# A change to a kernel

A Trainium2 kernel in raw Bass. Each change is traced through the code before it is run; then its result is given, and at the end why.

## The inputs

From the reference program:

~~~python
kernel_name = 'mk_lm_tower_d4_tok_ids512_r4_7ccc0a'
~~~

The reference program's inputs, by name, type and shape:

~~~text
x: int32 [8, 512]
L0_tok_conv_w: float32 [128, 8000, 3]
L0_attn_W_q: float32 [128, 128]
L0_attn_W_k: float32 [128, 128]
L0_attn_W_v: float32 [512, 128]
L0_attn_W_out: float32 [128, 512]
L0_ffn_gfc1_w: float32 [128, 128]
L0_ffn_gfc1_b: float32 [128]
L0_ffn_gfc2_w: float32 [8, 128]
L0_ffn_gfc2_b: float32 [8]
L0_ffn_W1: float32 [512, 128]
L0_ffn_b1: float32 [512]
L0_ffn_W2: float32 [128, 512]
L0_ffn_b2: float32 [128]
L0_ffn_ln_g: float32 [128]
L0_ffn_ln_b: float32 [128]
L0_ffn_tv_W1: float32 [8, 512, 128]
L0_ffn_tv_b1: float32 [8, 512]
L0_ffn_tv_W2: float32 [8, 128, 512]
L0_ffn_tv_b2: float32 [8, 128]
L0_ffn_tv_ln_g: float32 [8, 128]
L0_ffn_tv_ln_b: float32 [8, 128]
L1_attn_W_Q: float32 [128, 128]
L1_attn_W_K: float32 [128, 128]
L1_attn_W_V: float32 [128, 128]
L1_attn_W_G: float32 [128, 128]
L1_attn_W_O: float32 [128, 128]
L1_attn_gn_weight: float32 [128]
L1_attn_gn_bias: float32 [128]
L1_ffn_gate_weight: float32 [1, 128, 8]
L1_ffn_experts: float32 [8, 128, 128]
L2_attn_Wx: float32 [128, 64]
L2_attn_Wt: float32 [128, 64]
L2_attn_bt: float32 [64]
L2_attn_Wa: float32 [64, 1]
L2_attn_ba: float32 [1]
L2_ffn_router_w: float32 [8, 128]
L2_ffn_w_gate: float32 [8, 128, 256]
L2_ffn_w_up: float32 [8, 128, 256]
L2_ffn_w_down: float32 [8, 256, 128]
L3_attn_W: float32 [384, 128]
L3_attn_b: float32 [384]
L3_ffn_gate_w: float32 [64, 128]
L3_ffn_w1: float32 [64, 128, 64]
L3_ffn_w3: float32 [64, 128, 64]
L3_ffn_w2: float32 [64, 64, 128]
L3_ffn_sw1: float32 [128, 128]
L3_ffn_sw3: float32 [128, 128]
L3_ffn_sw2: float32 [128, 128]
~~~

## The kernel

This version passes the check below. Parts that the changes do not touch are left out, as marked.

~~~python
import numpy as np
import concourse.bass as bass
from concourse import mybir
from contextlib import ExitStack
F32 = mybir.dt.float32
I32 = mybir.dt.int32
U32 = mybir.dt.uint32
ALU = mybir.AluOpType
ACT = mybir.ActivationFunctionType
AX = mybir.AxisListType
P = 128
B, T, D = 8, 512, 128
NC_ = T // P
NT = B * NC_
# ... lines 15 to 17 left out
VOCAB, TAPS = 8000, 3
PAIRS = B // 2
LN_EPS = 1e-5
CE, CH, CAP = 64, 64, 256
ROUTE_SCALE = 2.5
class Layer(ExitStack):
    def __init__(self, nc):
        super().__init__()
        self.nc, self.sems = nc, []
    def semaphore(self, name):
        self.sems.append(self.nc.alloc_semaphore(name))
        return self.sems[-1]
    def sb(self, name, shape, dtype=F32):
        return self.enter_context(self.nc.sbuf_tensor(name, shape, dtype))
    def end(self):
        self.close()
        self.nc.clear_and_free_semaphores(self.sems)
        self.nc.all_engine_barrier()
class Signal:
    def __init__(self, ctx, nc, name, per=0):
        self.sem = ctx.semaphore(name)
        self.per = per
    def at(self, i, k):
        return i * self.per + k
def shape_constants():
    p = np.arange(P)
    t = np.arange(T)
    head = p // DH
    decay = np.log(1.0 - 2.0 ** (-5.0 - head.astype(np.float64)))
    shift = (p[:, None] + 1 == p[None, :])
    edge = (p[:, None] == P - 1) & (p[None, :] == 0)
    out = {
        "ident": np.eye(P),
        "prev": shift, "prev_edge": edge,
        "next": shift.T, "next_edge": edge.T,
        "causal": p[:, None] <= p[None, :],
        "same_head": head[:, None] == head[None, :],
        "head_col": head[:, None] == np.arange(NH)[None, :],
        "pair_mask": head[:, None] % 2 == (p // DV)[None, :],
        "parity": head[:, None] % 2 == np.arange(2)[None, :],
        "ones": np.ones((P, T)),
        "decay_q0": np.where(head[:, None] % 2 == 0, np.exp(decay[:, None] * t) / np.sqrt(float(DH)), 0.0),
        "decay_q1": np.where(head[:, None] % 2 == 1, np.exp(decay[:, None] * t) / np.sqrt(float(DH)), 0.0),
        "center": np.eye(P) - (head[:, None] == head[None, :]) / float(DH),
        "decay_k": np.exp(-decay[:, None] * t),
    }
    return {k: np.ascontiguousarray(v, dtype=np.float32) for k, v in out.items()}
class Memory:
    def __init__(self, ctx, nc, dram):
# ... lines 67 to 73 stand in the diff
    def sb(self, name, shape, dtype=F32):
        return self.ctx.enter_context(self.nc.sbuf_tensor(name, shape, dtype))
    def place(self, layer, name, at):
        self.w[name] = at
        self.loaded[name] = layer.semaphore(f"placed_{name}")
        return at, self.loaded[name], self.dram[name]
    def load(self, layer, name):
        src = self.dram[name]
        self.load_log.append(name)
        t = layer.enter_context(self.nc.sbuf_tensor(f"w_{name}_{len(self.load_log)}", list(src.shape), src.dtype))
        s = layer.semaphore(f"loaded_{name}_{len(self.load_log)}")
        self.w[name] = t
        self.loaded[name] = s
        return t, s, src
def part(view, c):
    return view[c].rearrange("p o d -> p (o d)") if isinstance(view, list) else view[:, c, :]
class Norm:
    def __init__(self, ctx, nc, m, tag, slots=(0, 1), tiles=NC_):
        self.nc, self.m, self.tiles = nc, m, tiles
        self.slots = slots
        n = len(slots)
        self.step = Signal(ctx, nc, tag + "_norm_step", 2 * n)
        self.var = Signal(ctx, nc, tag + "_norm_var", n)
        self.root = Signal(ctx, nc, tag + "_norm_root", n)
        self.ready = Signal(ctx, nc, tag + "_norm_ready", n)
    def vector_stats(self, dve, i, src):
        nc, m = self.nc, self.m
        for k, s in enumerate(self.slots):
            for c in range(self.tiles):
                last = nc.vector.bn_stats(m.nstat[s][:, c, :], part(src[k], c))
            last.then_inc(self.step.sem, 1)
    def vector_aggr(self, dve, i):
        nc, m, n = self.nc, self.m, len(self.slots)
        for k, s in enumerate(self.slots):
            dve.wait_ge(self.step.sem, self.step.at(i, k + 1))
            nc.vector.memset(m.fence[:, s:s + 1], 0.0)
            for c in range(self.tiles):
                last = nc.vector.bn_aggr(m.nmv[s][:, c, :], m.nstat[s][:, c, :])
            last.then_inc(self.step.sem, 1)
        for k, s in enumerate(self.slots):
            dve.wait_ge(self.step.sem, self.step.at(i, n + k + 1))
            nc.vector.tensor_scalar(m.nrstd[s][:, 0:self.tiles], m.nmv[s][:, 0:self.tiles, 1], LN_EPS, None, ALU.add).then_inc(self.var.sem, 1)
    def vector_scale(self, dve, i, src, out):
        nc, m = self.nc, self.m
        for k, s in enumerate(self.slots):
            dve.wait_ge(self.root.sem, self.root.at(i, k + 1))
            for c in range(self.tiles):
                last = nc.vector.tensor_scalar(out[k][:, c, :], part(src[k], c), m.nmv[s][:, c, 0:1],
                                               m.nrstd[s][:, c:c + 1], ALU.subtract, ALU.mult)
            last.then_inc(self.ready.sem, 1)
    def pair(self, i):
# ... lines 125 to 134 left out
def conv_attention_and_modulated_ffn(ctx, nc, m):
    S = range(2)
# ... lines 137 to 146 left out
    ids = m.sb("ids", [P, NT], I32)
# ... lines 148 to 150 left out
    rows = m.big[:, 0:NT * TAPS * D].rearrange("p (n k) -> p n k", n=NT)
# ... lines 152 to 158 left out
    ST = [m.ST[s][:, 0, 0:NS * P] for s in S]
    QP = lambda i, s: m.KM[s][:, 2 * (i % 2):2 * (i % 2) + 2, :].rearrange("p b t -> p (b t)")
    OT = [m.KM[s][:, 4:8, :] for s in S]
    A = [m.big[:, k * 4 * T:(k + 1) * 4 * T].rearrange("p (u c a t) -> p u c a t", u=4, c=2, a=2) for k in range(2)]
    v_even = ctx.sb("la_v", [P, 2, NC_, NH * DV])
    V = lambda i, s: m.big[:, (16 + 4 * s) * T:(20 + 4 * s) * T].rearrange("p (c n) -> p c n", c=NC_) if i % 2 else v_even[:, s, :, :]
# ... lines 165 to 171 left out
    UNITS = [(s, pair, half) for s in S for pair in range(NP) for half in range(2)]
# ... lines 173 to 190 left out
    HH = [m.big[:, (16 + 4 * s) * T:(20 + 4 * s) * T].rearrange("p (g n) -> p g n", g=G4) for s in S]
# ... lines 192 to 208 left out
    with nc.Block() as block:
        @block.sync
        def _(sp):
# ... lines 212 to 214 left out
            sp.dma_start(m.queues[0:CE * CAP, :].rearrange("(n p r) d -> p n (r d)", p=P, r=4),
                         m.zeros[:, :].rearrange("p (o x) -> p o x", o=1).broadcast_to([P, CE * CAP // T, T])).then_inc(m.queues_zero, 16)
# ... lines 217 to 229 left out
        def _(pool):
            pool.dma_start(ids[:, :], m.dram["ids"]).then_inc(ids_in.sem, 16)
            pool.wait_ge(ids_in.sem, 16)
            for n in range(NT):
# ... lines 234 to 246 left out
            for i in range(PAIRS):
                hs = norm.pair(i)
# ... lines 249 to 255 left out
        def _(dve):
# ... lines 257 to 262 left out
            def normed(i):
# ... lines 264 to 266 left out
                norm.vector(dve, i, norm.pair(i), XN)
# ... lines 268 to 304 left out
            def masks(i, us):
                for u in us:
                    s, pair, half = UNITS[u]
                    dve.wait_ge(sc_ps.sem, sc_ps.at(i, u + 1))
                    grp = 2 * s + pair
# ... lines 310 to 316 left out
            def residual(i):
                hs = norm.pair(i)
# ... lines 319 to 321 left out
            def gate_stats(i):
                dve.wait_ge(h_sb.sem, h_sb.at(i, 2))
                norm_g.vector_stats(dve, i, norm.pair(i))
                norm_g.vector_aggr(dve, i)
            def gate_norm(i):
                if i:
                    dve.wait_ge(gh_sb.sem, gh_sb.at(i - 1, 2))
                norm_g.vector_scale(dve, i, norm.pair(i), XG)
# ... lines 330 to 358 left out
            def inputs(i):
# ... lines 360 to 366 left out
                hs, res = norm.pair(i), RES(i)
# ... lines 368 to 377 left out
            def output(i):
                res = RES(i)
                for s in S:
# ... lines 381 to 383 left out
                    if i == 2 and s == 0:
                        dve.wait_ge(mh_sb.sem, mh_sb.at(0, 2))
                        norm_r.vector_stats(dve, 0, norm_r.pair(0))
                        norm_r.vector_aggr(dve, 0)
                    if i == 3 and s == 0:
                        dve.wait_ge(mh_sb.sem, mh_sb.at(2, 2))
                        norm_r.vector_scale(dve, 0, norm_r.pair(0), XN)
# ... lines 391 to 393 left out
            def scaled(i):
                hs, res = norm.pair(i), RES(i)
# ... lines 396 to 473 left out
        def _(act):
# ... lines 475 to 501 left out
            def outputs(i, s, pair):
                act.wait_ge(av_ps.sem, av_ps.at(i, 2 * s + pair + 1))
                if i:
                    act.wait_ge(y_ps.sem, y_ps.at(i - 1, s + 1))
                for x in range(2):
                    last = nc.scalar.copy(OT[s][:, 2 * pair + x, :], OB[x][:, :])
# ... lines 508 to 557 left out
        def _(pe):
# ... lines 559 to 616 left out
            def scores(i, us):
                for u in us:
                    s, pair, half = UNITS[u]
# ... lines 620 to 626 left out
                    for c in range(2):
                        for x in range(2):
                            r = 32 * (2 * pair + x)
# ... lines 630 to 633 left out
            def attend(i, s, pair):
                pe.wait_ge(a_sb.sem, a_sb.at(i, 8 * s + 4 * pair + 4))
                pe.wait_ge(st_sb.sem, st_sb.at(i, 4 + s + 1))
                if s == 0 and pair == 0:
                    if i:
                        pe.wait_ge(h_sb.sem, h_sb.at(i - 1, 2))
                else:
                    pe.wait_ge(ot_sb.sem, ot_sb.at(i, 2 * s + pair))
                for x in range(2):
                    g = 2 * pair + x
                    for c in range(NC_):
                        for par in range(2):
                            hd = 2 * g + par
                            nc.tensor.matmul(OB[x][DV * par:DV * par + DV, c * P:(c + 1) * P], V(i, s)[:, c, hd * DV:(hd + 1) * DV],
                                             A[(2 * s + pair) % 2][:, 2 * x + c // 2, c % 2, par, :], start=c == 0, stop=c == 0, skip_group_check=True)
                for c in range(1, NC_):
                    for x in range(2):
                        r = 32 * (2 * pair + x)
# ... lines 652 to 830 left out
def retention_and_balanced_experts(ctx, nc, m):
    S = range(2)
# ... lines 833 to 839 left out
    A = [m.big[:, s * 8 * T:(s + 1) * 8 * T].rearrange("p (u c a t) -> p u c a t", u=8, c=2, a=2) for s in S]
    VP = [[m.big[:, (16 + 2 * s + par) * T:(17 + 2 * s + par) * T].rearrange("p (c n) -> p c n", c=NC_) for par in range(2)] for s in S]
    V = [m.big[:, (20 + s) * T:(21 + s) * T].rearrange("p (c n) -> p c n", c=NC_) for s in S]
    Y, SQ = [m.big[:, (22 + s) * T:(23 + s) * T] for s in S], [m.ST[s][:, 1, :] for s in S]
    ST = [m.ST[s][:, 0, :] for s in S]
# ... lines 845 to 854 left out
    sq_sb, y_sb, var_ps, var_sb, root, rstd, wide_ps = (sig("sq_sb", 2), sig("y_sb", 2), sig("var_ps", 2), sig("var_sb", 2), sig("root", 1),
# ... lines 856 to 860 left out
    UNITS = [(s, half, pair) for s in S for half in range(2) for pair in range(2)]
    score_bank = lambda u, x: m.bank[2 * (u % 2) + x]
    N8 = NC_ * NH
    E, M, ITERS, HALVES = 8, T // 8, 8, 2
# ... lines 865 to 891 left out
    o = NT * (D + 1)
    KU0, QU0 = m.big[:, o:o + T], m.big[:, o + PAIRS * T:o + PAIRS * T + T]
    weight = lambda n, e: WT[n // TILES][:, n % NC_ * HE + n // NC_ % HB * E + e:n % NC_ * HE + n // NC_ % HB * E + e + 1]
    by_cb = lambda h: G8[h][:, :].rearrange("p (c b e) -> p c b e", c=NC_, b=HB)
    with nc.Block() as block:
# ... lines 897 to 927 left out
        def _(dve):
# ... lines 929 to 944 left out
            def masks(i, us):
                for u in us:
                    s, half, pair = UNITS[u]
                    dve.wait_ge(sc_ps.sem, sc_ps.at(i, u + 1))
                    for x in range(2):
                        nc.vector.tensor_tensor(A[s][:, 2 * (2 * pair + x) + half, :, :, :].rearrange("p c a t -> p (c a) t"),
# ... lines 951 to 953 left out
            def gate_norm(i):
# ... lines 955 to 957 left out
                norm_b.vector(dve, i, norm.pair(i), XB)
# ... lines 959 to 1030 left out
            for i in range(PAIRS):
                hs = norm.pair(i)
                if i + 1 < PAIRS:
                    masks(i, range(len(UNITS)))
                    norm.vector(dve, i, norm.pair(i + 1), XN)
# ... lines 1036 to 1062 left out
                for s in S:
                    dve.wait_ge(wide_ps.sem, wide_ps.at(i, s + 1))
                    nc.vector.tensor_tensor(Y[s], Y[s], OB[s][:, :], ALU.mult).then_inc(gn_sb.sem, 1)
                for s in S:
                    dve.wait_ge(gn_sb.sem, gn_sb.at(i, s + 1))
                    nc.vector.tensor_tensor(Y[s], Y[s], G[s], ALU.add).then_inc(sum_sb.sem, 1)
                if i + 1 == PAIRS:
                    ranked(0, 5)
                for s in S:
                    dve.wait_ge(th_sb.sem, th_sb.at(i, s + 1))
                    nc.vector.scalar_tensor_tensor(TH[s], TH[s], 1.0, Y[s], ALU.add, ALU.mult).then_inc(z_sb.sem, 1)
# ... lines 1074 to 1093 left out
            for k in range(ITERS):
                for part in range(6):
# ... lines 1096 to 1098 left out
                    elif part == 1:
                        dve.wait_ge(out_sb.sem, out_sb.at(2 * NC_ - 1, 1))
                        norm_a.vector_stats(dve, 0, norm.pair(0))
                    elif part == 4:
                        norm_a.vector_aggr(dve, 0)
            for r in range(M // 8):
                ranked(1, r)
                if r == 1:
                    norm_a.vector_scale(dve, 0, norm.pair(0), XN)
# ... lines 1108 to 1119 left out
        def _(act):
# ... lines 1121 to 1158 left out
            for i in range(PAIRS):
                for s in S:
                    act.wait_ge(av_ps.sem, av_ps.at(i, s + 1))
                    nc.scalar.activation(SQ[s], OB[s][:, :], ACT.Square).then_inc(sq_sb.sem, 1)
                    nc.scalar.activation(Y[s], OB[s][:, :], ACT.Copy, scale=w["gn"][:, 0:1]).then_inc(y_sb.sem, 1)
# ... lines 1164 to 1169 left out
                for s in S:
                    act.wait_ge(sum_sb.sem, sum_sb.at(i, s + 1))
                    nc.scalar.activation(TH[s], Y[s], ACT.Tanh, scale=0.5).then_inc(th_sb.sem, 1)
# ... lines 1173 to 1191 left out
        def _(pe):
# ... lines 1193 to 1234 left out
            def scores(i, us):
                for u in us:
                    s, half, pair = UNITS[u]
# ... lines 1238 to 1242 left out
                    for c in range(2):
                        for x in range(2):
                            r = 32 * (2 * pair + x)
# ... lines 1246 to 1268 left out
            def variances(i):
                for s in S:
                    pe.wait_ge(sq_sb.sem, sq_sb.at(i, s + 1))
                    pe.wait_ge(y_sb.sem, y_sb.at(i, s + 1))
# ... lines 1273 to 1413 left out
    def __init__(self, ctx, nc, m, tag, rows, E, per=1):
# ... lines 1415 to 1440 left out
def attention_and_experts(ctx, nc, m):
    S = range(2)
# ... lines 1443 to 1452 left out
    XA = m.big[:, 0:NT * (D + 1)].rearrange("p (n d) -> p n d", d=D + 1)
    o = NT * (D + 1)
    KU = m.big[:, o:o + PAIRS * T]
    QU = m.big[:, o + PAIRS * T:o + 2 * PAIRS * T]
# ... lines 1457 to 1470 left out
    E, H = 8, 256
# ... lines 1472 to 1511 left out
    XC = [m.big[:, B * B * D + B * D + s * T:B * B * D + B * D + (s + 1) * T].rearrange("p (c d) -> p c d", c=NC_) for s in S]
    XCT = [m.t512c[1][:, s, :] for s in S]
    BQ, BK = (m.big[:, B * B * D + k * B * D:B * B * D + (k + 1) * B * D] for k in (2, 3))
# ... lines 1515 to 1518 left out
    with nc.Block() as block:
# ... lines 1520 to 1541 left out
        def _(dve):
# ... lines 1543 to 1630 left out
            def project(i, step):
                if step == 0:
                    norm.vector_stats(dve, i - 1, norm.pair(i))
                    norm.vector_aggr(dve, i - 1)
                if step == 2:
# ... lines 1636 to 1638 left out
                    norm.vector_scale(dve, i - 1, norm.pair(i), XN)
# ... lines 1640 to 1867 left out
def batch_attention(ctx, nc, m):
    S = range(2)
# ... lines 1870 to 1874 left out
    PR = [m.big[:, l * L * D:(l + 1) * L * D] for l in range(L)]
    o = L * L * D
    V = [m.big[:, o + n * L * D:o + (n + 1) * L * D] for n in range(2)]
    QT, KT = m.big[:, o + 2 * L * D:o + 3 * L * D], m.big[:, o + 3 * L * D:o + 4 * L * D]
# ... lines 1879 to 1892 left out
    MX = [m.big[:, s * T:(s + 1) * T].rearrange("p (c d) -> p c d", c=NC_) for s in S]
# ... lines 1894 to 1903 left out
    with nc.Block() as block:
# ... lines 1905 to 1914 left out
        def _(dve):
            def add(c):
                for half in S:
# ... lines 1918 to 1920 left out
                    if c == NC_ - 1 and half == 0:
                        dve.wait_ge(h_sb.sem, h_sb.at(c, 1))
                        norm_m.vector(dve, 0, norm_m.pair(0), MX)
# ... lines 1924 to 2000 left out
        def _(pe):
# ... lines 2002 to 2020 left out
                    if c:
                        pe.wait_ge(q_sb.sem, q_sb.at(c - 1, s + 1))
                    for k in range(NC_):
                        nc.tensor.matmul(VP[s][:, k * P:(k + 1) * P], (XT[s] if c else XC[s])[:, k * P:(k + 1) * P], w["b_w"][:, 2 * D:3 * D],
                                         start=k == 0, stop=False, skip_group_check=True)
                    last = nc.tensor.matmul(VP[s][:, :].rearrange("p (l d) -> p l d", d=D), w["first_row"][:, :],
                                            w["b_b"][:, :].rearrange("p (o d) -> p o d", o=1).broadcast_to([P, NC_, D]), start=False, stop=True,
                                            skip_group_check=True)
                    last.then_inc(v_ps.sem, 1)
            for c in range(NC_):
                for half in S:
                    if c:
                        pe.wait_ge(qk.sem, made(c, 4 * half + 4))
                    if c and half == 0:
                        pe.wait_ge(sh_sb.sem, sh_sb.at(c - 1, 1))
                    for b in S:
                        o = 24 - 16 * half - 8 * b
                        for g in range(4):
                            last = nc.tensor.matmul(SP[32 * g:32 * g + 32, :], w["head_win"][:, o:o + 32],
                                                    QK[4 * half + g].rearrange("p (a b t) -> p a b t", b=2, t=P)[:, :, b, :],
                                                    start=half == 0 and b == 0, stop=half == 1 and b == 1)
                    last.then_inc(sc_ps.sem, 1)
                pe.wait_ge(sh_sb.sem, sh_sb.at(c, 1))
                if c:
                    pe.wait_ge(st.sem, st.at(c - 1, 2))
                for a in range(4):
                    last = nc.tensor.transpose(SPT[:, :].rearrange("p (l a y) -> p a l y", l=L, a=4)[:, a, :, :], SH[:, a * P:(a + 1) * P], w["ident"][:, :])
                last.then_inc(sct_ps.sem, 1)
                if c == 0:
                    values(0)
                if c + 1 < NC_:
                    project(c + 1)
                for half in S:
                    pe.wait_ge(pv.sem, pv.at(c, 4 * half + 4))
                    if c:
                        pe.wait_ge(h_sb.sem, h_sb.at(c - 1, half + 1))
                    every = m.big[:, 4 * half * L * D:4 * (half + 1) * L * D].rearrange("p (l m d) -> p l m d", l=4, m=L)
                    for k in range(L):
                        last = nc.tensor.matmul(OUT[half][:, :].rearrange("p (l d) -> p l d", d=D), w["ident"][:, :], every[:, :, k, :],
                                                start=k == 0, stop=k == L - 1)
                    last.then_inc(sum_ps.sem, 1)
            for s in S:
                pe.wait_ge(norm_m.ready.sem, s + 1)
                for k in range(NC_):
                    last = nc.tensor.transpose(TURN[s][:, k * P:(k + 1) * P], MX[s][:, k, :], w["ident"][:, :])
                last.then_inc(mt_ps.sem, 1)
def capacity_mixture(ctx, nc, m):
    S = range(2)
    w = m.w
# ... lines 2070 to 2076 stand in the diff
    late = [(n, *m.load(ctx, n)) for n in ("iota", "earlier", "spare", "sw1", "sw3", "sw2")]
    sig = named("cr_")
    R8 = 2 * NC_
    R9 = R8 + 1
    XNA = m.big[:, 0:NT * D].rearrange("p (n d) -> p n d", d=D)
    GX = [m.XT, m.t512a]
    area = [m.KM[s][:, :, :].rearrange("p a t -> p (a t)") for s in S]
    ne = lambda v: v.rearrange("p (n e) -> p n e", e=CE)
    en = lambda v: v.rearrange("p (e n) -> p e n", n=R9)
    SC = [area[0][:, p * T:(p + 1) * T] for p in S]
    OH = [ne(area[0][:, (2 + k) * T:(3 + k) * T]) for k in S]
    M, INCL, KEEP = (area[1][:, n * CE * R9:(n + 1) * CE * R9] for n in range(3))
    v8 = ctx.sb("cr_v8", [P, R8, 8])
    i8 = ctx.sb("cr_i8", [P, R8, 8], U32)
    ids, pos, val, slot, alt, part_of = (ctx.sb("cr_" + n, [P, 2, R8]) for n in ("ids", "pos", "val", "slot", "alt", "part"))
    sidx = ctx.sb("cr_sidx", [P, PAIRS, 2 * R8], I32)
    vsum = ctx.sb("cr_vsum", [P, R8])
    norms = [Norm(ctx, nc, m, f"cr{p}", slots=(2 * p, 2 * p + 1)) for p in S]
    B_STEPS, C_STEPS = 8, 12
    gx_ps, gx_sb, lg_ps, sc_sb = sig("xt_ps", 2), sig("xt_sb", 2), sig("lg_ps", 1), sig("sc_sb", 1)
    bst, cst, cu_sb, pos_ps, idx_sb, kept = sig("bst", B_STEPS), sig("cst", C_STEPS), sig("cu_sb", 1), sig("pos_ps", 1), sig("idx_sb", 1), sig("kept", 1)
    scattered, keep_in = sig("scattered", 0), sig("keep_in", 0)
    nth = lambda i: i // 2 - (i % 2 == 0)
    TB = lambda i, s: m.bank[2 * (i % 2) + s]
    LG, COUNT = (lambda i: m.bank[4 + i % 2]), (lambda i: m.bank[6 + i % 2])
    tiles = lambda i, s: XNA[:, (2 * i + s) * NC_:(2 * i + s + 1) * NC_, :]
    sig = named("cs_")
    SG = [m.t512b[s][:, :] for s in S]
    SHARED_G = lambda i, s: (TB(i, 0), LG(i))[s]
    SHARED_U = lambda i, s: (TB(i, 1), COUNT(i))[s]
    SHARED_Y = SHARED_G
    sg_ps, su_ps, sg_sb, s1_sb, s2_sb, sy_ps, sh_sb = (sig(n, 2) for n in ("g_ps", "u_ps", "g_sb", "s1_sb", "s2_sb", "y_ps", "h_sb"))
    sig = named("ce_")
    UN, SLOTS, DEEP, ROOM = CE // 2, 8, 4, 2
    QC = CAP // P
    X = lambda u: m.KM[0][:, u % SLOTS, :]
    Y = lambda u: m.KM[1][:, u % SLOTS, :]
    XT = lambda u: m.XT[u % 2]
    TH = lambda u: m.t512a[u % 2][:, u // 2 % 2 * CAP:(u // 2 % 2 + 1) * CAP]
    AA = lambda u: m.t512b[u % 2][:, u // 2 % 2 * CAP:(u // 2 % 2 + 1) * CAP]
    x_in = [sig(f"x_in{u}", 16) for u in range(SLOTS)]
    y_out = [sig(f"y_out{u}", 16) for u in range(SLOTS)]
    x_free, xt_ps, xt_sb, gu_ps, th_sb, a_sb = (sig(n) for n in ("x_free", "xt_ps", "xt_sb", "gu_ps", "th_sb", "a_sb"))
# ... lines 2120 to 2127 stand in the diff
    BACK = [m.KM[b // 2 % 2][:, 4 * (b % 2):4 * (b % 2) + 2, :].rearrange("p k (c d) -> p k c d", c=NC_) for b in range(4)]
    got = [[sig(f"got{b}_{k}") for k in range(2)] for b in range(B)]
    summed, first, stored = sig("summed"), sig("first"), sig("stored")
    with nc.Block() as block:
        @block.sync
        def _(sp):
            for _, t, sem, src in late:
                sp.dma_start(t[:, :], src).then_inc(sem, 16)
            sp.dma_start(w13[:, :, :].rearrange("p e n -> p (e n)"), m.dram["w13"]).then_inc(w13_in, 16)
            sp.dma_start(w2.rearrange("p q n -> p (q n)"), m.dram["w2_pairs"]).then_inc(w2_in, 16)
            sp.wait_ge(scattered.sem, 16 * 2 * NT)
            for u in range(UN):
                if u >= SLOTS:
                    sp.wait_ge(x_free.sem, u - SLOTS + 1)
                sp.dma_start(nd(X(u)), rows(m.queues, u)).then_inc(x_in[u % SLOTS].sem, 16)
            for b in range(B):
                sp.wait_ge(summed.sem, b + 1)
                sp.dma_start(m.out[b, :, :].rearrange("(c p) d -> p c d", p=P), m.h[:, b * NC_:(b + 1) * NC_, :]).then_inc(stored.sem, 16)
            sp.wait_ge(stored.sem, 16 * B)
        @block.gpsimd
        def _(pool):
            def scatter(i):
                if i:
                    pool.wait_ge(norms[i % 2].ready.sem, norms[i % 2].ready.at(nth(i), 2))
                pool.wait_ge(idx_sb.sem, i + 1)
                for s in S:
                    for c in range(NC_):
                        if i == 0 and s == 0 and c == NC_ - 1:
                            root(3)
                        for k in range(2):
                            q = k * R8 + s * NC_ + c
                            pool.indirect_dma_start(
                                out=m.queues, out_offset=bass.IndirectOffsetOnAxis(ap=sidx[:, i, q:q + 1].bitcast(U32), axis=0),
                                in_=tiles(i, s)[:, c, :], in_offset=None).then_inc(scattered.sem, 16)
            root = lambda i: norms[i % 2].gpsimd(pool, nth(i))
            nc.gpsimd.memset(KEEP, 1.0).then_inc(keep_in.sem, 1)
            pool.wait_ge(keep_in.sem, 1)
            nc.gpsimd.memset(en(KEEP)[:, :, 0:1], 0.0).then_inc(keep_in.sem, 1)
            root(1)
            pool.wait_ge(m.queues_zero, 16)
            root(2)
            for i in range(PAIRS):
                scatter(i)
            for u in range(UN):
                pool.wait_ge(y_sb.sem, u + 1)
                pool.dma_start(rows(m.results, u), nd(Y(u))).then_inc(y_out[u % SLOTS].sem, 16)
            for u in range(SLOTS):
                pool.wait_ge(y_out[u].sem, 16 * UN // SLOTS)
            pool.wait_ge(kept.sem, 2 * PAIRS)
# ... lines 2177 to 2186 left out
        def _(dve):
            def stats(i):
                norms[i % 2].vector_stats(dve, nth(i), norms[i % 2].pair(i))
                norms[i % 2].vector_aggr(dve, nth(i))
            def scale(i):
                norms[i % 2].vector_scale(dve, nth(i), norms[i % 2].pair(i), [tiles(i, s) for s in S])
            def choose(i):
# ... lines 2194 to 2199 left out
                over = lambda v: v.rearrange("p (n o) -> p n o", o=1).broadcast_to([P, R8, CE])
                iota = w["iota"][:, :].rearrange("p (o e) -> p o e", o=1).broadcast_to([P, R8, CE])
# ... lines 2202 to 2221 left out
            def place(i):
# ... lines 2223 to 2235 left out
                link(nc.vector.scalar_tensor_tensor(slot[:, :, :], ids[:, :, :], float(CAP), pos[:, :, :], ALU.mult, ALU.add))
                link(nc.vector.tensor_scalar(val[:, :, :], pos[:, :, :], float(CAP), None, ALU.is_lt))
# ... lines 2238 to 2248 left out
                nc.vector.tensor_copy(idx[:, i, :], place_of[:, i, :]).then_inc(kept.sem, 1)
                dve.wait_ge(idx_sb.sem, i + 1)
            def shared_products(i):
                for s in S:
                    dve.wait_ge(sg_sb.sem, sg_sb.at(i, s + 1))
                    nc.vector.tensor_tensor(SG[s], SG[s], SHARED_G(i, s)[:, :], ALU.mult).then_inc(s1_sb.sem, 1)
                for s in S:
                    dve.wait_ge(s1_sb.sem, s1_sb.at(i, s + 1))
                    dve.wait_ge(su_ps.sem, su_ps.at(i, s + 1))
                    nc.vector.tensor_tensor(SG[s], SG[s], SHARED_U(i, s)[:, :], ALU.mult).then_inc(s2_sb.sem, 1)
            def shared_sum(i):
                for s in S:
                    dve.wait_ge(sy_ps.sem, sy_ps.at(i, s + 1))
                    h = m.h[:, (2 * i + s) * NC_:(2 * i + s + 1) * NC_, :]
                    nc.vector.tensor_tensor(h, SHARED_Y(i, s)[:, :].rearrange("p (c d) -> p c d", c=NC_), h, ALU.add).then_inc(sh_sb.sem, 1)
            def routed_sum(b):
                for k in range(2):
                    dve.wait_ge(got[b][k].sem, 16 * NC_)
                    for c in range(NC_):
                        q = k * R8 + b % 2 * NC_ + c
                        h = m.h[:, b * NC_ + c, :]
                        last = nc.vector.scalar_tensor_tensor(h, BACK[b % 4][:, k, c, :], share[:, b // 2, q:q + 1], h, ALU.mult, ALU.add)
                    last.then_inc((summed if k else first).sem, 1)
                    if k == 0:
                        dve.wait_ge(first.sem, b + 1)
            stats(1)
            dve.wait_ge(m.loaded["iota"], 16)
            dve.wait_ge(keep_in.sem, 2)
            choose(0)
            scale(1)
            stats(2)
            dve.wait_ge(m.loaded["spare"], 16)
            place(0)
            shared_products(0)
            scale(2)
            stats(3)
            shared_sum(0)
            choose(1)
            scale(3)
            place(1)
            for i in range(2, PAIRS):
                choose(i)
                shared_products(i - 1)
                place(i)
                shared_sum(i - 1)
            shared_products(PAIRS - 1)
            shared_sum(PAIRS - 1)
            def last_part(u):
# ... lines 2297 to 2303 stand in the diff
                dve.wait_ge(a_sb.sem, u + 1)
                if u >= DEEP:
                    dve.wait_ge(y_ps.sem, u - DEEP + 1)
                nc.vector.tensor_tensor(AA(u), TH(u), GU(u)[:, CAP:2 * CAP], ALU.mult).then_inc(aa_sb.sem, 1)
                if u >= 2:
                    last_part(u - 2)
            last_part(UN - 2)
            last_part(UN - 1)
            dve.wait_ge(sh_sb.sem, sh_sb.at(PAIRS - 1, 2))
            for b in range(B):
                routed_sum(b)
        @block.scalar
        def _(act):
            def scores(i):
                for s in S if i else ():
                    act.wait_ge(gx_ps.sem, gx_ps.at(i - 1, s + 1))
                    if i >= 2:
                        act.wait_ge(su_ps.sem, su_ps.at(i - 2, s + 1))
                    nc.scalar.copy(GX[i % 2][s][:, :], TB(i, s)[:, :]).then_inc(gx_sb.sem, 1)
                act.wait_ge(lg_ps.sem, i + 1)
                if i >= 2:
                    act.wait_ge(cu_sb.sem, i - 1)
                nc.scalar.activation(SC[i % 2], LG(i)[:, :], ACT.Sigmoid).then_inc(sc_sb.sem, 1)
            def shared_gate(i):
                for s in S:
                    act.wait_ge(sg_ps.sem, sg_ps.at(i, s + 1))
                    if i:
                        act.wait_ge(sy_ps.sem, sy_ps.at(i - 1, s + 1))
                    nc.scalar.activation(SG[s], SHARED_G(i, s)[:, :], ACT.Sigmoid).then_inc(sg_sb.sem, 1)
            scores(0)
            scores(1)
            for i in range(PAIRS):
                shared_gate(i)
                if i + 2 < PAIRS:
                    scores(i + 2)
            act.wait_ge(su_ps.sem, su_ps.at(PAIRS - 1, 2))
            for u in range(UN + 1):
                if u < UN:
                    act.wait_ge(xt_ps.sem, u + 1)
                    if u >= ROOM:
                        act.wait_ge(gu_ps.sem, u - ROOM + 1)
                    nc.scalar.copy(XT(u)[:, :], XP(u)[:, :]).then_inc(xt_sb.sem, 1)
                if u >= 1:
                    v = u - 1
                    act.wait_ge(gu_ps.sem, v + 1)
                    if v >= DEEP:
                        act.wait_ge(aa_sb.sem, v - DEEP + 1)
                    nc.scalar.activation(TH(v), GU(v)[:, 0:CAP], ACT.Tanh, scale=0.5).then_inc(th_sb.sem, 1)
        @block.tensor
        def _(pe):
            def gate(i):
# ... lines 2355 to 2361 left out
                for s in S:
                    if i:
                        pe.wait_ge(gx_sb.sem, gx_sb.at(i - 1, s + 1))
                    for c in range(NC_):
                        n = s * NC_ + c
                        last = nc.tensor.matmul(LG(i)[:, n * CE:(n + 1) * CE], GX[i % 2][s][:, c * P:(c + 1) * P], w["c_gate"][:, :], start=True, stop=True)
# ... lines 2368 to 2373 left out
                nc.tensor.matmul(into, w["earlier"][:, :], en(M)[:, :, 1:R9].rearrange("p e n -> p n e"), start=True, stop=False)
                nc.tensor.matmul(into, w["ones"][:, 0:P], en(INCL)[:, :, 0:R8].rearrange("p e n -> p n e"), start=False, stop=True).then_inc(pos_ps.sem, 1)
            def shared_hidden(i):
                for s in S:
                    if s == 0:
                        if i:
                            pe.wait_ge(gx_sb.sem, gx_sb.at(i - 1, 2))
                    else:
                        pe.wait_ge(sc_sb.sem, i + 1)
                    nc.tensor.matmul(SHARED_G(i, s)[:, :], w["sw1"][:, :], GX[i % 2][s][:, :], start=True, stop=True).then_inc(sg_ps.sem, 1)
                for s in S:
                    if s == 1:
                        pe.wait_ge(cst.sem, cst.at(i, 2))
                    nc.tensor.matmul(SHARED_U(i, s)[:, :], w["sw3"][:, :], GX[i % 2][s][:, :], start=True, stop=True).then_inc(su_ps.sem, 1)
            def shared_out(i):
                for s in S:
                    pe.wait_ge(s2_sb.sem, s2_sb.at(i, s + 1))
                    for c in range(NC_):
                        last = nc.tensor.matmul(SHARED_Y(i, s)[:, c * P:(c + 1) * P], SG[s][:, c * P:(c + 1) * P], w["sw2"][:, :], start=True, stop=True)
                    last.then_inc(sy_ps.sem, 1)
            pe.wait_ge(m.loaded["c_gate"], 16)
            gate(0)
            pe.wait_ge(m.loaded["earlier"], 16)
            count(0)
            gate(1)
            for name in ("sw1", "sw3", "sw2"):
                pe.wait_ge(m.loaded[name], 16)
            shared_hidden(0)
            shared_out(0)
            gate(2)
            count(1)
            for i in range(1, PAIRS - 1):
                shared_hidden(i)
                count(i + 1)
                shared_out(i)
                if i + 2 < PAIRS:
                    gate(i + 2)
            shared_hidden(PAIRS - 1)
            shared_out(PAIRS - 1)
            pe.wait_ge(sh_sb.sem, sh_sb.at(PAIRS - 1, 2))
            pe.wait_ge(w13_in, 16)
            pe.wait_ge(w2_in, 16)
            for u in range(UN + 3):
                if u < UN:
                    pe.wait_ge(x_in[u % SLOTS].sem, 16 * (u // SLOTS + 1))
                    if u >= ROOM:
                        pe.wait_ge(xt_sb.sem, u - ROOM + 1)
                    for n in range(2 * QC):
                        last = nc.tensor.transpose(XP(u)[:, n * P:(n + 1) * P], X(u)[:, n * P:(n + 1) * P], w["ident"][:, :])
                    last.then_inc(xt_ps.sem, 1)
                if 1 <= u <= UN:
                    v = u - 1
                    pe.wait_ge(xt_sb.sem, v + 1)
                    if v >= DEEP:
                        pe.wait_ge(aa_sb.sem, v - DEEP + 1)
                    for k in range(2):
                        for a in range(2):
                            last = nc.tensor.matmul(GU(v)[a * CH:(a + 1) * CH, k * CAP:(k + 1) * CAP], w13[:, 2 * v + a, k * CH:(k + 1) * CH],
                                                    XT(v)[:, a * CAP:(a + 1) * CAP], start=True, stop=True)
                            if k == a == 0:
                                last.then_inc(x_free.sem, 1)
                    last.then_inc(gu_ps.sem, 1)
                if u >= 3:
                    v = u - 3
                    pe.wait_ge(aa_sb.sem, v + 1)
# ... lines 2439 to 2445 stand in the diff
    m.nstat = [m.sb(f"nstat{s}", [P, NC_, 6]) for s in range(4)]
    m.nmv = [m.sb(f"nmv{s}", [P, NC_, 2]) for s in range(4)]
    m.nrstd = [m.sb(f"nrstd{s}", [P, NC_]) for s in range(4)]
    m.fence = m.sb("fence", [P, 4])
    m.pool_fence = m.sb("pool_fence", [P, 2])
    m.minus_half = m.sb("minus_half", [P, 64])
    m.XN = [m.sb(f"XN{s}", [P, NC_, D]) for s in range(2)]
    m.XT = [m.sb(f"XT{s}", [P, T]) for s in range(2)]
    m.t512a = [m.sb(f"t512a{s}", [P, T]) for s in range(2)]
    m.t512b = [m.sb(f"t512b{s}", [P, T]) for s in range(2)]
    m.t512c = [m.sb(f"t512c{s}", [P, 2, T]) for s in range(2)]
    m.KM = [m.sb(f"KM{s}", [P, NH, T]) for s in range(2)]
    m.A = [m.big[:, s * 4 * T:(s + 1) * 4 * T].rearrange("p (a c t) -> p a c t", a=4, c=NC_) for s in range(2)]
    o = 8 * T
    m.V = [m.big[:, o + s * 4 * T:o + (s + 1) * 4 * T].rearrange("p (c n) -> p c n", c=NC_) for s in range(2)]
    o = 16 * T
    m.OT = [m.big[:, o + s * 4 * T:o + (s + 1) * 4 * T].rearrange("p (g n) -> p g n", g=NC_) for s in range(2)]
    m.XNA = m.big[:, 0:8 * T].rearrange("p (n d) -> p n d", d=D)
    m.XTA = m.big[:, 8 * T:16 * T]
    m.KTOK = [m.sb(f"KTOK{s}", [P, 3, D]) for s in range(2)]
    m.ST = [m.sb(f"ST{s}", [P, 3, T]) for s in range(2)]
def build(nc, dram, out, upto=None):
    whole = Layer(nc)
    with whole:
        m = Memory(whole, nc, dram)
        workspace(m)
        m.out = out
        m.queues = nc.dram_tensor("queues", (CE * CAP + 2 * NT * P, D), F32).ap()
        m.results = nc.dram_tensor("results", (CE * CAP, D), F32).ap()
        m.zeros = m.sb("zeros", [P, T])
        m.queues_zero = whole.semaphore("queues_zero")
        m.early = ["ones", "causal", "same_head", "head_col", "wq", "wk", "wv", "wout"]
        with nc.Block() as block:
            @block.gpsimd
            def _(pool):
                nc.gpsimd.memset(m.minus_half[:, :], -0.5)
                nc.gpsimd.memset(m.zeros[:, :], 0.0)
                nc.gpsimd.memset(m.h_more[:, NT:NT + 2 * NC_, :], 0.0)
        for layer in LAYERS[:upto]:
            own = Layer(nc)
            layer(own, nc, m)
            own.end()
        if upto is not None:
            stored = whole.semaphore("stored")
            with nc.Block() as block:
                @block.sync
                def _(sp):
                    sp.dma_start(out.rearrange("b (c p) d -> p (b c) d", p=P), m.h[:, :, :]).then_inc(stored, 16)
                    sp.wait_ge(stored, 16)
LAYERS = [conv_attention_and_modulated_ffn, retention_and_balanced_experts, attention_and_experts,
          batch_attention, capacity_mixture]
def laid_out(inputs):
    a = {k: np.asarray(v) for k, v in inputs.items()}
    row = lambda x: np.ascontiguousarray(x)
    out = dict(shape_constants())
    out["ids"] = row(a["x"].reshape(NT, P).T)
    out["table"] = row(a["L0_tok_conv_w"].transpose(1, 2, 0).reshape(VOCAB, TAPS * D))
# ... lines 2503 to 2505 left out
    out["wout"] = row(a["L0_attn_W_out"].T.reshape(NC_, P, D).transpose(1, 0, 2).reshape(P, NC_ * D))
    E, R = 8, 16
    rep = lambda x: row(np.repeat(x, R, axis=-1))
    spread = lambda x: row(np.concatenate([x[:, None, :], np.zeros((E, R - 1, x.shape[1]), x.dtype)], axis=1).reshape(P, -1))
    out["gfc1"] = row(a["L0_ffn_gfc1_w"].T)
    out["gfc1_b"] = row(a["L0_ffn_gfc1_b"].reshape(P, 1))
    out["gfc2_rep"] = rep(a["L0_ffn_gfc2_w"].T)
    out["gfc2_b"] = rep(a["L0_ffn_gfc2_b"]).reshape(P, 1)
    out["task_b1"] = spread(a["L0_ffn_tv_b1"])
    out["b1"] = row(a["L0_ffn_b1"].reshape(4, P).T)
    tb2 = spread(a["L0_ffn_tv_b2"])
    tb2[1] = a["L0_ffn_b2"]
    out["task_b2"] = tb2
    zeros = np.zeros((P - 1 - E, 2 * D), np.float32)
    out["ln_rows"] = row(np.concatenate([
        np.concatenate([a["L0_ffn_ln_g"], a["L0_ffn_ln_b"]])[None],
        np.concatenate([a["L0_ffn_tv_ln_g"], a["L0_ffn_tv_ln_b"]], axis=1), zeros]))
    coef = np.zeros((P, P), np.float32)
    coef[0], coef[1:1 + E] = 1.0 - 0.03 * E, 0.03
    out["ln_coef"] = coef
    p = np.arange(P)
    out["gate_row"] = row(np.stack([p % R == 0, p == 1], axis=1).astype(np.float32))
    out["gate_pad"] = row(np.concatenate([np.zeros((P, R)), p[:, None] % R == np.arange(R)[None], np.zeros((P, R))], axis=1).astype(np.float32))
    out["task_W1"] = row(a["L0_ffn_tv_W1"].reshape(E, 512, 8, R).transpose(0, 3, 2, 1).reshape(P, 8 * 512))
    out["task_W2"] = row(a["L0_ffn_tv_W2"].reshape(E, D, 4, 8, R).transpose(0, 4, 3, 2, 1).reshape(P, 8 * 4 * D))
    out["W1"] = row(a["L0_ffn_W1"].T)
    out["W2"] = row(a["L0_ffn_W2"].reshape(D, 4, P).transpose(2, 1, 0).reshape(P, 4 * D))
    for n in "QKGO":
        out["r_w" + n.lower()] = row(a["L1_attn_W_" + n])
    out["r_wvt"] = row(a["L1_attn_W_V"].T)
    out["gn"] = row(np.stack([a["L1_attn_gn_weight"], a["L1_attn_gn_bias"]], axis=1))
    out["gate_w"] = row(a["L1_ffn_gate_weight"][0])
    out["experts"] = row(a["L1_ffn_experts"].transpose(1, 0, 2).reshape(D, 8 * D))
    q = np.arange(B * 8)
    later = (p[:, None] // 8 == q[None] // 8) & (p[:, None] > q[None])
    out["later_expert"] = row(later.astype(np.float32))
    wx, wt = a["L2_attn_Wx"], a["L2_attn_Wt"]
    out["a_wx"], out["a_wt"] = row(wx), row(wt)
    out["a_bt"] = row(np.tile(a["L2_attn_bt"], 2).reshape(P, 1))
    wa = np.zeros((P, 62), np.float32)
    wa[0:64, 30], wa[64:128, 31] = a["L2_attn_Wa"][:, 0], a["L2_attn_Wa"][:, 0]
    out["a_wa"] = wa
    out["a_ba"] = row(np.tile(a["L2_attn_ba"], P).reshape(P, 1))
    out["router"] = row(a["L2_ffn_router_w"].T)
    out["ramp"] = row(np.tile(np.arange(64, 0, -1, dtype=np.float32), (P, 1)))
    out["wgu"] = row(np.concatenate([a["L2_ffn_w_gate"], a["L2_ffn_w_up"]], axis=2).transpose(1, 0, 2).reshape(P, -1))
    out["wdown"] = row(a["L2_ffn_w_down"].reshape(8, 2, P, D).transpose(2, 0, 1, 3).reshape(P, -1))
    qkv = lambda x: x.reshape((NH, 3, DH) + x.shape[1:]).swapaxes(0, 1).reshape(x.shape)
    out["b_w"] = row(qkv(a["L3_attn_W"]).T)
    out["b_b"] = row(np.tile(qkv(a["L3_attn_b"])[2 * D:], (P, 1)))
    out["b_col"] = row(qkv(a["L3_attn_b"]).reshape(3, P).T)
    out["first_row"] = np.repeat((p == 0).astype(np.float32)[:, None], P, axis=1)
    out["head_win"] = np.concatenate([np.zeros((P, 24)), p[:, None] // DH == np.arange(NH)[None], np.zeros((P, 24))], axis=1).astype(np.float32)
    out["c_gate"] = row(a["L3_ffn_gate_w"].T)
    out["iota"] = row(np.tile(np.arange(CE, dtype=np.float32), (P, 1)))
    out["earlier"] = row((p[:, None] < p[None, :]).astype(np.float32))
    out["spare"] = row((CE * CAP + np.arange(2 * NT)[None, :] * P + p[:, None]).astype(np.float32))
    for n in ("sw1", "sw3", "sw2"):
# ... lines 2564 to 2573 stand in the diff
    from concourse.bass_utils import run_bass_kernel_spmd
    nc = bacc.Bacc("TRN2", target_bir_lowering=False, num_devices=1)
    arrays, dram = {}, {}
    for name, a in laid_out(inputs).items():
        arrays["in_" + name] = a
        dram[name] = nc.dram_tensor("in_" + name, a.shape, mybir.dt.from_np(a.dtype), kind="ExternalInput").ap()
    out = nc.dram_tensor("out_h", (B, T, D), F32, kind="ExternalOutput").ap()
    build(nc, dram, out)
    r = run_bass_kernel_spmd(nc, [arrays], core_ids=[0])
    return r.results[0]["out_h"]
~~~

## The check

Each version is built for the chip and then run in the instruction-level simulator with its race detector on. The run must end, and the outputs must be finite and agree with the reference within bounds. A version can fail by a data race, a semaphore race, a deadlock, NaN or inf, wrong values, a read of memory that it has not written, or a refusal by the build. The simulator fills memory that was never written with NaN and refuses most reads of bytes that still belong to an earlier tile.

## Change 1, to the kernel above

~~~diff
--- before.py
+++ after.py
@@ -67,7 +67,9 @@
         self.ctx, self.nc, self.dram = ctx, nc, dram
         self.h_more = self.sb("h", [P, NT + 2 * NC_, D])
         self.h = self.h_more[:, 0:NT, :]
-        self.bank = [ctx.enter_context(nc.psum_tensor(f"bank{n}", [P, T], F32)) for n in range(8)]
+        self.bank = [ctx.enter_context(nc.psum_tensor(f"bank{n}", [P, T], F32)) for n in range(6)]
+        self.two_banks = ctx.enter_context(nc.psum_tensor("two_banks", [P, 2, T], F32))
+        self.bank += [self.two_banks[:, n, :] for n in range(2)]
         self.w = {}
         self.loaded = {}
         self.load_log = []
@@ -2070,7 +2072,7 @@
     named = lambda tag: lambda name, per=0: Signal(ctx, nc, tag + name, per)
     w13 = ctx.sb("w13", [P, CE, 2 * CH])
     w13_in, w2_in = ctx.semaphore("loaded_w13"), ctx.semaphore("loaded_w2")
-    w2 = m.big[:, NT * D:NT * D + CE // 2 * 2 * D].rearrange("p (q n) -> p q n", n=2 * D)
+    w2 = m.big[:, NT * D:NT * D + CE // 2 * D].rearrange("p (q n) -> p q n", n=D)
     place_of = ctx.sb("place", [P, PAIRS, 4 * NC_])
     share = ctx.sb("share", [P, PAIRS, 4 * NC_])
     idx = ctx.sb("cc_idx", [P, PAIRS, 4 * NC_], I32)
@@ -2120,8 +2122,7 @@
     aa_sb, y_ps, y_sb = (sig(n) for n in ("aa_sb", "y_ps", "y_sb"))
     XP = lambda u: m.bank[u % 2]
     GU = lambda u: m.bank[2 + u % DEEP]
-    YP = lambda u: m.bank[6 + u % 2]
-    acf = lambda v: v.rearrange("p (a c f) -> p a c f", a=2, c=QC)
+    YP = lambda u: m.two_banks[:, :, u % 2 * CAP:(u % 2 + 1) * CAP]
     rows = lambda t, u: t[u * 2 * CAP:(u + 1) * 2 * CAP, :].rearrange("(a p c) d -> p a (c d)", a=2, c=QC)
     nd = lambda v: v.rearrange("p (a n) -> p a n", a=2)
     sig = named("cc_")
@@ -2297,7 +2298,7 @@
                 dve.wait_ge(y_ps.sem, u + 1)
                 if u >= SLOTS:
                     dve.wait_ge(y_out[u % SLOTS].sem, 16 * (u // SLOTS))
-                nc.vector.tensor_scalar(acf(Y(u)), YP(u)[:, :].rearrange("p (c a f) -> p a c f", a=2, c=QC), 0.5, None, ALU.mult).then_inc(y_sb.sem, 1)
+                nc.vector.tensor_scalar(nd(Y(u)), YP(u), 0.5, None, ALU.mult).then_inc(y_sb.sem, 1)
             for u in range(UN):
                 dve.wait_ge(th_sb.sem, u + 1)
                 nc.vector.scalar_tensor_tensor(TH(u), TH(u), 1.0, GU(u)[:, 0:CAP], ALU.add, ALU.mult).then_inc(a_sb.sem, 1)
@@ -2439,7 +2440,9 @@
                     if v >= ROOM:
                         pe.wait_ge(y_sb.sem, v - ROOM + 1)
                     for c in range(QC):
-                        last = nc.tensor.matmul(YP(v)[:, c * 2 * D:(c + 1) * 2 * D], AA(v)[:, c * P:(c + 1) * P], w2[:, v, :], start=True, stop=True)
+                        for a in range(2):
+                            last = nc.tensor.matmul(YP(v)[:, a, c * D:(c + 1) * D], AA(v)[a * CH:(a + 1) * CH, c * P:(c + 1) * P],
+                                                    w2[a * CH:(a + 1) * CH, v, :], start=True, stop=True)
                     last.then_inc(y_ps.sem, 1)
 def workspace(m):
     m.big = m.sb("big", [P, 12288 + 0])
@@ -2564,10 +2567,7 @@
         out[n] = row(a["L3_ffn_" + n])
     out["w13"] = row(np.concatenate([a["L3_ffn_w1"], a["L3_ffn_w3"]], axis=2).transpose(1, 0, 2).reshape(P, -1))
     w2 = a["L3_ffn_w2"].reshape(CE // 2, 2, CH, D)
-    pairs = np.zeros((2, CH, CE // 2, 2, D), w2.dtype)
-    for e in range(2):
-        pairs[e, :, :, e] = w2[:, e].transpose(1, 0, 2)
-    out["w2_pairs"] = pairs.reshape(P, -1)
+    out["w2_pairs"] = row(w2.transpose(1, 2, 0, 3).reshape(P, -1))
     return out
 def kernel(**inputs):
     import concourse.bacc as bacc
~~~

### Trace

1. The diff, hunk by hunk.
- Hunk 1: `bank6` and `bank7` become one PSUM tensor `two_banks` of shape `[P, 2, T]` fp32; `m.bank[6]` and `m.bank[7]` are its two halves.
- Hunk 2: the `w2` view of `m.big` shrinks from `CE // 2 * 2 * D` to `CE // 2 * D` columns, with `n=D`.
- Hunk 3: `YP(u)` becomes columns `u % 2 * CAP` to `(u % 2 + 1) * CAP` of both banks; `acf` is removed.
- Hunk 4: the VectorE evacuation in `last_part` reads `YP(u)` and writes `nd(Y(u))`; it still increments `y_sb`.
- Hunk 5: each down-projection matmul is split over `a` into two matmuls that contract over `CH` = 64 partitions; `y_ps` stays on the last one.
- Hunk 6: `w2_pairs` loses its zero blocks and is laid out densely.

2. PSUM space and the other users of banks 6 and 7. Six tensors of 512 fp32 take 2 KiB each, and `two_banks` takes 2 × 512 × 4 = 4096 bytes. The total is 6 × 2048 + 4096 = 16384 bytes per partition, as before. The halves `two_banks[:, n, :]` are 2 KiB each, so after six whole banks they fall on banks 6 and 7. `COUNT(i)`, which is `m.bank[6 + i % 2]`, and `SHARED_U(i, 1)` keep a whole bank each. Uses of `m.bank[6]` and `m.bank[7]` in earlier layers lie mostly in lines left out.

3. The layout of `w2`. `w2` on the host has axes (q, e, h, d) = (32, 2, 64, 128). `transpose(1, 2, 0, 3)` gives (e, h, q, d), and `reshape(P, -1)` puts partition `e * 64 + h` first with 32 × 128 = 4096 columns. The SBUF view runs from column `NT * D` = 4096 to 8192 of `m.big`, 4096 columns, clear of `XNA` at 0 to 4096. The load `sp.dma_start(w2.rearrange("p q n -> p (q n)"), m.dram["w2_pairs"])` has equal shapes on both sides, and TensorE waits with `pe.wait_ge(w2_in, 16)` before the loop. So `w2[a * CH:(a + 1) * CH, v, :]` is expert `2v + a`, fully written.

4. The arithmetic. `GU(v)[a * CH:(a + 1) * CH, ...]` holds expert `2 * v + a`, so `AA(v)` has expert a's hidden units on partitions 64a to 64a + 63. The new matmul takes `AA(v)[a * CH:(a + 1) * CH, c * P:(c + 1) * P]`, 64 × 128, against a 64 × 128 slice of `w2`; both operands start at partition 64a. The output is 128 tokens × 128 columns in `YP(v)[:, a, c * D:(c + 1) * D]`. With `QC` = 256 // 128 = 2 the four matmuls fill (a, c, f), the order that `acf(Y(u))` had and that `nd(Y(u))` now has as `[P, 2, 256]`. Every column read is written with `start=True`, so the values agree once the accesses are ordered.

5. Row tiles on TensorE. Does the split put two row tiles into one bank? Index `a` selects the row tile (partition 0 or 64) and also the bank: a = 0 writes bank 6, a = 1 writes bank 7. The Trainium skill, page "PSUM — Partial Sum Buffer", forbids different row tiles in one bank at the same time; here each bank receives one row tile only. This suspicion closes on the index `YP(v)[:, a, ...]`. Each `start=True` clears written-bits over the whole bank but not data, and no group accumulates, so the other parity's columns keep their values.

6. Which banks each unit occupies. Before, `YP(0)` was bank 6, `YP(1)` bank 7, `YP(2)` bank 6 again. Now `YP(0)` is columns 0 to 255 of banks 6 and 7, `YP(1)` is columns 256 to 511 of banks 6 and 7, `YP(2)` columns 0 to 255 of both again. Every unit's matmuls write both banks on all four quadrants, and every `tensor_scalar` in `last_part` reads both banks on all four quadrants.

7. The waits between TensorE's write of unit v and VectorE's read of unit v − 1. TensorE waits with `pe.wait_ge(aa_sb.sem, v + 1)` and, for `v >= ROOM`, `pe.wait_ge(y_sb.sem, v - ROOM + 1)` with `ROOM` = 2.
- VectorE's order is: `AA(0)`, `AA(1)`, `AA(2)`, `last_part(0)`, `AA(3)`, `last_part(1)`, and so on, since `last_part(u - 2)` follows `AA(u)`.
- v = 0 (trip u = 3): waits `aa_sb >= 1`, writes columns 0 to 255, sets `y_ps` to 1. `last_part(0)` waits `y_ps >= 1` and reads them.
- v = 1 (trip u = 4): waits `aa_sb >= 2` and has no `y_sb` wait. Earlier in that trip TensorE waits `x_in[4] >= 16`, `xt_sb >= 3` and `xt_sb >= 4`; the `aa_sb` wait for `GU(3)` is skipped because 3 < `DEEP`.
- Does `xt_sb >= 4` imply that `last_part(0)` is done? ScalarE's copy for u = 3 waits `xt_ps >= 4` and `gu_ps >= 2`; its `aa_sb` wait begins only at v = 4. None of these follows `y_sb`.
- So the matmuls into `YP(1)` are unordered against the read of `YP(0)`, on the same two banks.

8. A middle trip and the last. For v = 10 (trip u = 13) TensorE waits `aa_sb >= 9` for `GU(12)`, `aa_sb >= 11`, and `y_sb >= 9`, which covers `last_part(8)`. `last_part(9)` is issued after `AA(11)` and raises `y_sb` to 10, a value that TensorE first asks for at v = 11. For v = 31 the wait is `y_sb >= 30`, covering `last_part(29)`, while `last_part(UN - 2)` reads `YP(30)` with no order against it. The wait protects the same columns two units back, which sufficed when parity chose the bank. It now leaves the neighbouring unit open on each of the 31 pairs.

9. Do disjoint columns make this safe? The bytes differ: columns 0 to 255 against 256 to 511. The Trainium skill, page "PSUM — Partial Sum Buffer", states that two engines on one bank and quadrant collide whether they touch the same bytes or disjoint columns, that colliding readers mostly get wrong data, and that PSUM must be guarded by bank and quadrant, not by address. A TensorE write beside a VectorE read of banks 6 and 7 is that case.

10. Remaining places. No wait or increment is added or removed: `y_ps` still counts one per unit on the last matmul, and matmuls complete in program order, so semaphore counts stand and no cycle appears. The last earlier reader of `COUNT(3)` as `SHARED_U` precedes `shared_sum(3)`, and `pe.wait_ge(sh_sb.sem, sh_sb.at(PAIRS - 1, 2))` covers it. The `tensor_scalar` has one PSUM input whose later step of 512 elements stays inside the 1024-element row of `two_banks`.

11. Weighing. Layout, values, space and semaphore counts close in steps 2 to 5 and 10. The open fault is the missing order of steps 7 to 9, present on every schedule because no semaphore chain links the two accesses, and first met at `YP(1)` against `last_part(0)`. Wrong values would only follow from it. The forecast is a PSUM bank conflict reported as a data race on `two_banks`.

Verdict before the run: it fails with a data race (chance of passing: 12 in 100).

### Result

The version failed with a data race.

~~~text
PsumBankConflict: PSUM bank conflict (core 0): DVE READ(two_banks) and the earlier PE WRITE(two_banks) both use PSUM bank 6, partitions 0-31, and nothing orders them: the earlier instruction is PE instruction #5857 and engine DVE is only synchronized with PE instructions through #5846.
Prior Instruction I-19633 :  PE Matmult out=[dt.float32@two_banks_set+384:[[1024, 128], [1, 128]]] in=[dt.float32@big_set+4224:[[12288, 64], [1, 128]], dt.float32@t512b1_set+128:[[512, 64], [1, 128]]] start_tensor_calc=True stop_tensor_calc=True tile_size=(64, 128) tile_position=(0, 0) 
Current Instruction I-18857 : DVE TensorScalarPtr wait:S[ce_y_ps]>=1 out=[dt.float32@KM1_set:[[4096, 128], [1, 512]]] in=[dt.float32@two_banks_set:[[1024, 128], [512, 2], [1, 256]], 0.5] op0=AluOpType.mult reverse0=False op1=AluOpType.bypass reverse1=False apply_transpose=False is_tensor_scalar_addr=False is_scalar_tensor_tensor=False is_tensor_tensor_scan=False negate_second_output=False  update:S[ce_y_sb]++1
~~~

## Trying a fix

Step 7 found this. The prior Matmult, offset 384 on `two_banks` with weights at 4224 = 4096 + 128, is unit 1, a = 0, c = 1: PE #5857. DVE's read at `S[ce_y_ps]>=1` is `last_part(0)`, synchronized only through #5846. Every write must await the preceding unit's read.

~~~diff
--- before.py
+++ after.py
@@ -2438,6 +2438,6 @@
                     v = u - 3
                     pe.wait_ge(aa_sb.sem, v + 1)
-                    if v >= ROOM:
-                        pe.wait_ge(y_sb.sem, v - ROOM + 1)
+                    if v:
+                        pe.wait_ge(y_sb.sem, v)
                     for c in range(QC):
                         for a in range(2):
~~~

`y_sb >= v` orders TensorE's write of unit v after `last_part(v - 1)`, while `y_ps` orders each read after its own write. A deadlock is the new risk: `last_part(v - 1)` follows `AA(v + 1)`, which needs `GU(v + 1)` from trip v + 2, before the trip v + 3 that waits. The last unit needs 31 increments, and from TensorE `last_part(30)` needs only earlier instructions. `ROOM` stays 2 elsewhere. Left-out users of the merged banks are a small remaining risk. Chance of passing: 93 in 100.

The patched version passed the check.

The run confirms that `pe.wait_ge(y_sb.sem, v)` orders each `YP` write after the preceding unit's read, and that no deadlock follows; the patched version was not run on a chip. The patch cures the fault and adds no order beyond what the shared banks need. It gives up the overlap of unit v's down-projection with the read of unit v − 1. The 64-partition matmuls and dense `w2` stay.

## Why change 1 failed

The rule is in the Trainium skill, page "PSUM — Partial Sum Buffer": two engines that access one bank and quadrant at the same time collide, even on disjoint columns. Before the change parity picked the bank, so a `y_sb` wait that looked two units back sufficed. A chip whose two accesses overlap raises `PSUM_COLLISION` and the colliding read mostly gets wrong data (not run).

The trace in hindsight. Steps 6 and 7 decided it, and step 9 gave the rule. The result settles that the build accepts the two-bank `tensor_scalar` read of step 10 and the 64-partition matmuls of steps 4 and 5; the patched version keeps both, with `a` choosing the bank. Step 2 rested on left-out lines for earlier users of banks 6 and 7, and on the allocation order for bank numbers; the message confirms bank 6. The trace named no second fault, and the patched version met none.

To carry over. When a change moves double-buffer parity in PSUM from the bank index to a column range, list the banks each unit touches and check that the waits order the TensorE write of unit v against the read of unit v − 1, not only of the unit that shares its columns.
